# A change to a kernel

A Trainium2 kernel in raw Bass. Each change is traced through the code before it is run; then its result is given, and at the end why.

## The inputs

The reference program's inputs, by name, type and shape:

~~~text
x: float32 [4, 512, 512]
ctx_512: float32 [4, 512, 128]
L0_attn_Wq: float32 [512, 1024]
L0_attn_Wk: float32 [512, 1024]
L0_attn_Wv: float32 [512, 2048]
L0_attn_Wg: float32 [512, 2048]
L0_attn_Ws: float32 [512, 1024]
L0_attn_Wo: float32 [2048, 512]
L0_attn_g_norm_weight: float32 [128]
L0_ffn_gate_w: float32 [1408, 512]
L0_ffn_up_w: float32 [1408, 512]
L0_ffn_down_w: float32 [512, 1408]
L0_ffn_gate_s: float32 [1408]
L0_ffn_up_s: float32 [1408]
L0_ffn_down_s: float32 [512]
~~~

## The kernel

This version passes the check below. Parts that the changes do not touch are left out, as marked.

~~~python
import concourse.bass as bass
from concourse import mybir
from contextlib import ExitStack
F32 = mybir.dt.float32
F32R = mybir.dt.float32r
ALU = mybir.AluOpType
ACT = mybir.ActivationFunctionType
AX = mybir.AxisListType
P = 128
B = 4
T = 512
D = 512
KT = D // P
TT = T // P
NTT = B * TT
EPS = 1e-5
PAIRS = 8
DK = 64
DV = 128
NSTEP = PAIRS * B
QK_SCALE = DK ** -0.5
CLAMP = 32.0
PROJ = 7
S, VG, Q, K = 0, 1, 5, 6
CHUNKS = [[(0, 0, 0)], [(1, 0, P)], [(3, P, 2 * P), (2, 0, 2 * P)]]
CHUNK_AT = [0, 512, 896]
CHUNK_LEN = [512, 384, 384]
KEY_AT = [0, 512, 896, 896 + 2 * P]
CAUSAL = 1280
QH = 32
KVH = 8
# ... lines 32 to 38 stand in the diff
IC = INTER // P
def wait(eng, sem, value):
    if isinstance(value, int) and value <= 0:
        return
    eng.wait_ge(sem, value)
def mm3(pe, out, w, x, start, stop):
    (w_hi, w_lo), (x_hi, x_lo) = w, x
    pe.matmul(out, w_lo, x_hi, start=start, stop=False)
    pe.matmul(out, w_hi, x_lo, start=False, stop=False)
    return pe.matmul(out, w_hi, x_hi, start=False, stop=stop)
class Norm:
    def __init__(self, ctx, nc, name, acc, slots):
        self.nc, self.acc = nc, acc
        self.stats = ctx.enter_context(nc.sbuf_tensor(name + "_stats", [P, slots, TT, 6], F32))
        self.mv = ctx.enter_context(nc.sbuf_tensor(name + "_mv", [P, slots, TT, 2], F32))
        self.rstd = ctx.enter_context(nc.sbuf_tensor(name + "_rstd", [P, slots, TT], F32))
        self.eps = ctx.enter_context(nc.sbuf_tensor(name + "_eps", [P, TT], F32))
        self.minus_half = ctx.enter_context(nc.sbuf_tensor(name + "_minus_half", [P, TT], F32))
        self.const_ready = ctx.enter_context(nc.semaphore(name + "_const"))
        self.stats_ready = ctx.enter_context(nc.semaphore(name + "_stats_ready"))
        self.mv_ready = ctx.enter_context(nc.semaphore(name + "_mv_ready"))
        self.var_ready = ctx.enter_context(nc.semaphore(name + "_var_ready"))
        self.rstd_ready = ctx.enter_context(nc.semaphore(name + "_rstd_ready"))
        self.done = ctx.enter_context(nc.semaphore(name + "_done"))
    def constants(self):
        self.nc.gpsimd.memset(self.eps[:, :], EPS).then_inc(self.const_ready, 1)
        self.nc.gpsimd.memset(self.minus_half[:, :], -0.5).then_inc(self.const_ready, 1)
    def rows(self, b, t):
        return self.acc[:, bass.ds(b * TT + t, 1), :].rearrange("p o d -> p (o d)")
    def statistics(self, b, slot):
        for t in range(TT):
            last = self.nc.vector.bn_stats(self.stats[:, slot, t, :], self.rows(b, t))
        last.then_inc(self.stats_ready, 1)
    def aggregate(self, slot):
        for t in range(TT):
            last = self.nc.vector.bn_aggr(self.mv[:, slot, t, :], self.stats[:, slot, t, :])
        last.then_inc(self.mv_ready, 1)
    def inverse_deviation(self, pool, slot, turn):
        nc = self.nc
        pool.wait_ge(self.mv_ready, turn + 1)
        nc.gpsimd.tensor_tensor(self.rstd[:, slot, :], self.mv[:, slot, :, 1], self.eps[:, :], ALU.add)\
            .then_inc(self.var_ready, 1)
        pool.wait_ge(self.var_ready, turn + 1)
        nc.gpsimd.tensor_tensor(self.rstd[:, slot, :], self.rstd[:, slot, :], self.minus_half[:, :], ALU.pow)\
            .then_inc(self.rstd_ready, 1)
    def apply(self, dve, b, slot, turn):
        dve.wait_ge(self.rstd_ready, turn + 1)
        for t in range(TT):
            a = self.rows(b, t)
            self.nc.vector.tensor_scalar(a, a, self.mv[:, slot, t, 0:1], self.rstd[:, slot, t:t + 1],
                                         ALU.subtract, ALU.mult).then_inc(self.done, 1)
def phase_attention(nc, x, Wq, Wk, Wv, Wg, Ws, Wo, gw, acc, ident, norm):
    with ExitStack() as ctx:
        def sb(name, shape, dt=F32):
            return ctx.enter_context(nc.sbuf_tensor("a_" + name, shape, dt))
        def sem(name):
            return ctx.enter_context(nc.semaphore("a_" + name))
# ... lines 96 to 134 left out
        ps = ctx.enter_context(nc.psum_tensor("a_ps", [P, 8, 512], F32))
# ... lines 136 to 140 left out
        HALF = [slice(0, DK), slice(DK, P)]
# ... lines 142 to 145 left out
        const_ready = sem("const_ready")
# ... lines 147 to 205 left out
        def at(n, k):
            return isinstance(n, int) and n == k
        block = ctx.enter_context(nc.Block())
        def load_projections(sp, p):
            for w, m in enumerate((Ws, Wq, Wk)):
                sp.dma_start(raw_qks[:, :, w, :],
                             m[:, bass.ts(p, P)].rearrange("(k p) c -> p k c", p=P)).then_inc(raw_qks_in, 16)
            for w, m in enumerate((Wv, Wg)):
                sp.dma_start(raw_vg[:, :, w, :],
                             m[:, bass.ts(p, 2 * DV)].rearrange("(k p) c -> p k c", p=P)).then_inc(raw_vg_in, 16)
        def load_output(sp, p):
            sp.wait_ge(qks_ready, p + 1)
            sp.dma_start(raw_wo, Wo[bass.ts(p, 2 * DV), :].rearrange("(k p) c -> p k c", p=P)).then_inc(raw_wo_in, 16)
        @block.sync
        def _(sp):
            for b in range(B):
                sp.dma_start(acc[:, TT * b:TT * (b + 1), :],
                             x[b].rearrange("(t p) d -> p t d", p=P)).then_inc(x_in[b], 16)
                if b == 0:
                    load_projections(sp, 0)
            sp.dma_start(gw_half[:, :], gw.rearrange("(p o) -> p o", o=1)).then_inc(gw_in, 16)
            load_output(sp, 0)
            with sp.Fori(1, PAIRS) as p:
                sp.wait_ge(wo_ready, p)
                sp.wait_ge(vg_ready, p)
                load_projections(sp, p)
                load_output(sp, p)
        @block.gpsimd
        def _(pool):
# ... lines 235 to 241 left out
            pool.wait_ge(norm.const_ready, 2)
            nc.gpsimd.affine_select(out=ident[:, :], in_=ident[:, :], compare_op=ALU.not_equal, fill=1.0, base=0,
                                    pattern=[[-1, P]], channel_multiplier=1).then_inc(const_ready, 1)
            for m in (0, 2):
                nc.gpsimd.affine_select(out=mask[:, m, :], in_=mask[:, m, :], compare_op=ALU.is_ge, fill=0.0,
                                        base=0, pattern=[[1, P]], channel_multiplier=-1).then_inc(const_ready, 1)
            def split(raw, hi, lo, hi_ready, ready, k):
                nc.gpsimd.tensor_tensor(hi, raw, zero[:, :, :].broadcast_to(raw.shape), ALU.add).then_inc(hi_ready, 1)
                pool.wait_ge(hi_ready, k)
                nc.gpsimd.tensor_tensor(lo, raw, hi.bitcast(F32), ALU.subtract).then_inc(ready, 1)
# ... lines 252 to 268 left out
            def step(n, p, j, first, last):
# ... lines 270 to 307 left out
        def _(pe):
            def transpose4(bank, blocks):
                for i, src in enumerate(blocks):
                    last = pe.transpose(bank[:, i * P:(i + 1) * P], src, ident[:, :])
                return last
            def transpose_x(b):
                pe.wait_ge(x_in[b], 16)
                for k in range(KT):
                    wait(pe, xlo_ready, b * KT + k - 1)
                    transpose4(ch[k % 2], [acc[:, TT * b + t, k * P:(k + 1) * P] for t in range(TT)])\
                        .then_inc(xt_done, 1)
            def project(m, i, b, pair):
                bank = pj[(b + i) % 2]
                if i == S:
                    wait(pe, right_ready, 2 * m)
                    pe.wait_ge(qks_ready, pair + 1)
                elif i == VG:
                    wait(pe, left_ready, 2 * m)
                    pe.wait_ge(vg_ready, pair + 1)
                elif i == VG + 1:
# ... lines 328 to 330 left out
                for k in range(KT):
                    if i in (S, Q, K):
                        w = (S, Q, K).index(i)
                        mm = mm3(pe, bank, (qks_hi[:, k, w, :], qks_lo[:, k, w, :]),
                                 (xT_hi[:, k, b * T:(b + 1) * T], xT_lo[:, k, b * T:(b + 1) * T]), k == 0, k == KT - 1)
                    else:
                        t = b * T + (i - VG) * P
                        mm = mm3(pe, bank, (xT_hi[:, k, t:t + P], xT_lo[:, k, t:t + P]),
                                 (vg_hi[:, k, :], vg_lo[:, k, :]), k == 0, k == KT - 1)
                mm.then_inc(proj_done, 1)
            def chunks(n, which):
                for c in range(3):
                    for h in range(2):
# ... lines 344 to 346 left out
                        elif c == 2:
                            pe.wait_ge(chunk_act, 4 * n + 2 * which + h + 1)
                        for i, col, first in CHUNKS[c]:
                            out = bank[:, col:col + T - first]
                            pe.matmul(out, left[:, h, i * P:(i + 1) * P], right_hi[:, h, first:T],
                                      start=True, stop=False)
                            mm = pe.matmul(out, left[:, h, i * P:(i + 1) * P], right_lo[:, h, first:T],
                                           start=False, stop=True)
                        mm.then_inc(chunk_done, 1)
# ... lines 356 to 359 left out
            def project_out(n, pair):
                pe.wait_ge(wo_ready, pair + 1)
                wait(pe, oTlo_ready, 2 * n)
                for t in range(TT):
                    if t >= 2:
                        wait(pe, added, 4 * (n - 1) + t - 1)
                    for h in range(2):
                        mm = mm3(pe, ob[t % 2], (oT_hi[:, h, t * P:(t + 1) * P], oT_lo[:, h, t * P:(t + 1) * P]),
                                 (wo_hi[:, h, :], wo_lo[:, h, :]), h == 0, h == 1)
                    mm.then_inc(wo_done, 1)
            def slots(n):
                pe.wait_ge(masked, 4 * n + 2)
                pe.wait_ge(chunk_dve, 8 * n + 4)
                for i in range(TT):
                    for h in range(2):
                        mm = pe.matmul(okb[DK * h:DK * (h + 1), i * P:T], e[:, i, DK * h:DK * (h + 1)],
                                       causal[:, h, KEY_AT[i]:KEY_AT[i] + T - i * P],
                                       start=(i == 0), stop=(i == TT - 1))
                mm.then_inc(okT_done, 1)
            def values(n, j):
# ... lines 380 to 383 left out
                for t in range(TT):
                    for h in range(2):
                        for i in range(t + 1):
                            at = KEY_AT[i] + (t - i) * P
                            c = (2 * (t % 2) + h) * P
                            mm = pe.matmul(ob[t // 2][:, c:c + P], causal[:, h, at:at + P],
                                           v[:, j % 2, i, h * DV:(h + 1) * DV], start=(i == 0), stop=(i == t))
                    if t % 2:
                        mm.then_inc(o_done, 1)
# ... lines 393 to 396 left out
            def step(n, p, j, first, last):
# ... lines 398 to 407 left out
                if not first:
# ... lines 409 to 416 left out
                if not first:
# ... lines 418 to 431 left out
            pe.wait_ge(const_ready, 1)
# ... lines 433 to 444 left out
        def _(act):
            def high_x(b):
                for k in range(KT):
                    act.wait_ge(xt_done, b * KT + k + 1)
                    nc.scalar.copy(xT_hi[:, k, b * T:(b + 1) * T], ch[k % 2]).then_inc(xhi_ready, 1)
            def high_left(src):
                for h in range(2):
                    nc.scalar.copy(left[HALF[h], h, :], src[HALF[h], :]).then_inc(left_hi_ready, 1)
            def high_right(src):
                for h in range(2):
                    for half in (h, 1 - h):
                        nc.scalar.copy(right_hi[HALF[half], h, :], src[HALF[h], :]).then_inc(right_hi_ready, 1)
            def copy_proj(m, i, b):
# ... lines 458 to 461 left out
                elif i == K:
                    high_left(bank)
                elif i == S:
                    act.wait_ge(clip_done, m + 1)
                    nc.scalar.activation(eT[:, :], eT[:, :], ACT.Exp).then_inc(eT_ready, 1)
                else:
                    nc.scalar.copy(v[:, b % 2, i - VG, :], bank[:, 0:2 * DV]).then_inc(v_ready, 1)
# ... lines 469 to 471 left out
            def copy_chunk0(n, which):
                for h in range(2):
                    wait(act, chunk_done, 12 * n + 6 * which + h + 1)
                    nc.scalar.copy(causal[:, h, 0:CHUNK_LEN[0]], ch[h]).then_inc(chunk_act, 1)
# ... lines 476 to 480 left out
            def copy_e(m):
                act.wait_ge(e_done, m + 1)
                wait(act, sq_done, 2 * m)
                nc.scalar.copy(e[:, :, :].rearrange("p i c -> p (i c)"), tb).then_inc(e_ready, 1)
            def step(n, p, j, first, last):
# ... lines 486 to 494 left out
                if not first:
# ... lines 496 to 527 left out
        def _(dve):
            def low_x(b):
                for k in range(KT):
                    dve.wait_ge(xhi_ready, b * KT + k + 1)
                    nc.vector.tensor_tensor(xT_lo[:, k, b * T:(b + 1) * T], ch[k % 2],
                                            xT_hi[:, k, b * T:(b + 1) * T].bitcast(F32), ALU.subtract)\
                        .then_inc(xlo_ready, 1)
            def low_left(src, turn):
                for h in range(2):
                    dve.wait_ge(left_hi_ready, 2 * turn + h + 1)
                    nc.vector.tensor_tensor(left[HALF[1 - h], h, :], src[HALF[h], :],
                                            left[HALF[h], h, :].bitcast(F32), ALU.subtract).then_inc(left_ready, 1)
            def low_right(src, turn):
                for h in range(2):
                    dve.wait_ge(right_hi_ready, 4 * turn + 2 * h + 2)
                    for half in (h, 1 - h):
                        low = nc.vector.tensor_tensor(right_lo[HALF[half], h, :], src[HALF[h], :],
                                                      right_hi[HALF[h], h, :].bitcast(F32), ALU.subtract)
# ... lines 546 to 569 left out
            def low_oT(n):
                for h in range(2):
                    wait(dve, oThi_ready, 2 * (n - 1) + h + 1)
                    nc.vector.scalar_tensor_tensor(out=oT_lo[:, h, :], in0=ob[h],
                                                   scalar=gw_half[:, 0:1], in1=oT_hi[:, h, :].bitcast(F32),
                                                   op0=ALU.mult, op1=ALU.subtract).then_inc(oTlo_ready, 1)
            def add_out(n, b):
                for t in range(TT):
                    wait(dve, wo_done, 4 * (n - 1) + t + 1)
                    a = acc[:, TT * b + t, :]
# ... lines 580 to 585 left out
            def step(n, p, j, first, last):
                b1 = (j + 1) % B
                norm_now = at(p, PAIRS - 1) and j > 0
# ... lines 589 to 593 left out
                if not first:
# ... lines 595 to 604 left out
                nc.vector.tensor_tensor(pv, scores,
                                        mx[:, :].rearrange("p (g o) -> p g o", o=1).broadcast_to([P, 2 * TT, DK]),
                                        ALU.subtract).then_inc(sub_ready, 1)
# ... lines 608 to 613 left out
                if not first:
                    add_out(n, (j - 1) % B)
                dve.wait_ge(pvT_done, n + 1)
                nc.vector.tensor_tensor(wT, okb, rz[:, :], ALU.mult).then_inc(wT_ready, 1)
                dve.wait_ge(sum_ready, n + 1)
                nc.vector.reciprocal(rs[:, :], rowsum[:, :]).then_inc(rs_ready, 1)
                dve.wait_ge(wT_ready, n + 1)
                low_right(wT, 2 * n + 1)
                if norm_now:
                    statistics(n, j - 1)
                if not last:
                    gating(n + 1, VG + 2, b1)
                    gating(n + 1, VG + 3, b1)
                mask_chunks(n, 1)
                if norm_now:
                    norm.apply(dve, j - 1, j - 1, j - 1)
                if not last:
                    low_right(pj[(b1 + Q) % 2], 2 * n + 2)
                    low_left(pj[(b1 + K) % 2], 2 * n + 2)
                for half in range(2):
                    dve.wait_ge(sq_done, 2 * n + half + 1)
                    nc.vector.tensor_tensor(og[:, 4 * half:4 * half + 4, :].rearrange("p g c -> p (g c)"), ob[half],
                                            gate[:, j % 2, 2 * half:2 * half + 2, :].rearrange("p t c -> p (t c)"),
                                            ALU.mult).then_inc(og_ready, 1)
                if not last:
                    inverse_z(n + 1)
            low_x(0)
            clip(0, 0)
            for i in range(4):
                gating(0, VG + i, 0)
                if i == 0:
                    low_x(1)
            low_right(pj[Q % 2], 0)
            low_left(pj[K % 2], 0)
            inverse_z(0)
            dve.wait_ge(const_ready, 3)
            each_pair(dve, step)
            low_oT(NSTEP)
            add_out(NSTEP, B - 1)
            statistics(NSTEP, B - 1)
            norm.apply(dve, B - 1, B - 1, B - 1)
def phase_cross(nc, ctx_in, acc, ident, norm):
    with ExitStack() as ctx:
        def sb(name, shape, dt=F32):
            return ctx.enter_context(nc.sbuf_tensor("x_" + name, shape, dt))
        def sem(name):
            return ctx.enter_context(nc.semaphore("x_" + name))
        xrows = sb("xrows", [P, 2, TT, P])
# ... lines 662 to 668 stand in the diff
        nm = sb("nm", [P, 2, TT, 2, 4])
        mhl = sb("mhl", [P, 2, TT, 2, 2, 4])
        mT = sb("mT", [16, 2, T])
        avs = sb("avs", [P, 2, T])
        rec = sb("rec", [P, 2, TT, 4])
        avn = sb("avn", [P, 2, TT, 4, DH])
        zero = sb("zero", [P, 1])
        ps = ctx.enter_context(nc.psum_tensor("x_ps", [P, 8, 512], F32))
        mxb = [ps[:, 0, :], ps[:, 1, :]]
# ... lines 678 to 686 stand in the diff
        opsT_ready = sem("opsT_ready")
        max_done = sem("max_done")
        max_read = sem("max_read")
        mhi_ready = sem("mhi_ready")
        mhl_ready = sem("mhl_ready")
        mT_done = sem("mT_done")
        mT_ready = sem("mT_ready")
        mrow_in = sem("mrow_in")
        score_done = sem("score_done")
        exp_done = sem("exp_done")
        av_done = sem("av_done")
        avs_ready = sem("avs_ready")
        avT_done = sem("avT_done")
        rec_ready = sem("rec_ready")
        avn_ready = sem("avn_ready")
        added = sem("added")
        block = ctx.enter_context(nc.Block())
        def each_batch(eng, body):
            body(0, True, False)
            with eng.Fori(1, B - 1) as b:
                body(b, False, False)
            body(B - 1, False, True)
        @block.sync
        def _(sp):
            def put_max_rows(u, q):
                sp.wait_ge(mT_ready, u + 1)
                for par in range(2):
                    for part in range(2):
                        sp.dma_start(qs[ROWS * par + MAXROW + part:ROWS * par + MAXROW + part + 1, q, :, :].bitcast(F32),
# ... lines 716 to 725 stand in the diff
            put_max_rows(0, 0)
            def body(b, first, last):
                for q in range(4):
                    if not (last and q == 3):
                        put_max_rows(b * 4 + q + 1, (q + 1) % 4)
                    if not last:
                        get_rows(b * 4 + q + 4, b + 1, q)
            each_batch(sp, body)
# ... lines 734 to 785 stand in the diff
                for q in range(4):
                    u = b * 4 + q
                    if not (last and q == 3):
                        split_max(u + 1, (q + 1) % 4)
                    if not (last and q >= 1):
                        operands(u + 3, b if q == 0 else b + 1, (q + 3) % 4)
                    if q == 0 and not first:
                        norm.inverse_deviation(pool, 0, B + b - 1)
            each_batch(pool, body)
            norm.inverse_deviation(pool, 0, 2 * B - 1)
        @block.tensor
        def _(pe):
# ... lines 798 to 816 stand in the diff
                              start=True, stop=True).then_inc(max_done, 1)
            def transpose_max(u, q):
                pe.wait_ge(mhl_ready, u + 1)
                for t in range(TT):
                    mm = pe.transpose(trb[0:16, t * P:(t + 1) * P],
                                      mhl[:, q % 2, t].rearrange("p a b c -> p (a b c)"), ident[:, :])
                mm.then_inc(mT_done, 1)
            def scores(u, q, s):
                g, t, pair = s // 8, s // 2 % 4, s % 2
                if s == 0:
                    pe.wait_ge(mrow_in, 64 * (u + 1))
                wait(pe, exp_done, 16 * u + s - 1)
                for par in range(2):
# ... lines 830 to 843 stand in the diff
                pe.wait_ge(avs_ready, 2 * u + g + 1)
                for t in range(TT):
                    mm = pe.transpose(trb[:, t * P:(t + 1) * P], avs[:, g, t * P:(t + 1) * P], ident[:, :])
                mm.then_inc(avT_done, 1)
            for u in range(2):
# ... lines 849 to 856 stand in the diff
                for q in range(4):
                    u = b * 4 + q
                    for s in range(16):
                        scores(u, q, s)
# ... lines 861 to 882 stand in the diff
                                pe.wait_ge(opsT_ready, TILES * (u + 3))
                            transpose_max(u + 1, (q + 1) % 4)
                        if s == 13:
                            if last and q == 3:
                                wait(pe, avn_ready, 2 * u)
                            else:
# ... lines 889 to 909 stand in the diff
                for i in range(TILES):
                    copy_operand(u, u, i)
            copy_max(0, 0)
            def body(b, first, last):
                for q in range(4):
# ... lines 915 to 930 stand in the diff
        @block.vector
        def _(dve):
            def reduce_max(u, q, i):
                if i == 0:
                    wait(dve, mhl_ready, u - 1)
                for par in range(2):
                    dve.wait_ge(max_done, 32 * u + 2 * i + par + 1)
                    nc.vector.tensor_reduce(nm[:, q % 2, i % 4, par, i // 4:i // 4 + 1], mxb[par], AX.X, ALU.max,
                                            negate=True).then_inc(max_read, 1)
            def normalise(u, g):
                dve.wait_ge(avT_done, 2 * u + g + 1)
                rows = trb.rearrange("p (t h c) -> p t h c", t=TT, h=4)
                nc.vector.reciprocal(rec[:, g, :, :], rows[:, :, :, DH]).then_inc(rec_ready, 1)
                dve.wait_ge(rec_ready, 2 * u + g + 1)
                nc.vector.tensor_tensor(avn[:, g], rows[:, :, :, 0:DH],
                                        rec[:, g].rearrange("p t (h o) -> p t h o", o=1).broadcast_to([P, TT, 4, DH]),
                                        ALU.mult).then_inc(avn_ready, 1)
            def add(u, b, q, g):
# ... lines 949 to 954 stand in the diff
                for q in range(4):
                    u = b * 4 + q
# ... lines 957 to 977 stand in the diff
                        if s == 14:
                            add(u, b, q, 0)
            each_batch(dve, body)
            normalise(UNITS - 1, 1)
            add(UNITS - 1, B - 1, 3, 1)
            dve.wait_ge(added, 2 * UNITS)
            norm.statistics(B - 1, 0)
            dve.wait_ge(norm.stats_ready, 2 * B)
            norm.aggregate(0)
            norm.apply(dve, B - 1, 0, 2 * B - 1)
def phase_ffn(nc, gate_w, up_w, down_w, gate_s, up_s, down_s, out, acc, ident, norm):
    with ExitStack() as ctx:
        def sb(name, shape, dt=F32):
            return ctx.enter_context(nc.sbuf_tensor("f_" + name, shape, dt))
        def sem(name):
            return ctx.enter_context(nc.semaphore("f_" + name))
        xT_hi = sb("xT_hi", [P, KT, B * T], F32R)
        xT_lo = sb("xT_lo", [P, KT, B * T], F32R)
        raw_gu = sb("raw_gu", [P, 2, D])
        raw_down = sb("raw_down", [P, KT, P])
        down = sb("down", [P, KT, P])
        gu_hi = sb("gu_hi", [P, 2, D], F32R)
        gu_lo = sb("gu_lo", [P, 2, D], F32R)
        down_hi = sb("down_hi", [P, D], F32R)
        down_lo = sb("down_lo", [P, D], F32R)
        gs_half = sb("gs_half", [P, IC])
        us = sb("us", [P, IC])
        both = sb("both", [P, IC])
        ds = sb("ds", [P, KT])
        half = sb("half", [P, IC])
        now = sb("now", [P, 2])
        h = sb("h", [P, 2, T])
        h_hi = sb("h_hi", [P, 2, T], F32R)
        h_lo = sb("h_lo", [P, 2, T], F32R)
        ps = ctx.enter_context(nc.psum_tensor("f_ps", [P, 8, 512], F32))
        gub = [[ps[:, 0, :], ps[:, 1, :]], [ps[:, 2, :], ps[:, 3, :]]]
        dnb = [ps[:, 4, :], ps[:, 5, :]]
        trb = [ps[:, 6, :], ps[:, 7, :]]
        scales_in = sem("scales_in")
        half_ready = sem("half_ready")
        scales_ready = sem("scales_ready")
        raw_gu_in = sem("raw_gu_in")
        raw_down_in = sem("raw_down_in")
        down_scaled = sem("down_scaled")
        scale_now = sem("scale_now")
        xt_done = sem("xt_done")
# ... lines 1024 to 1047 left out
        def _(sp):
            def load(c):
                for w, m in enumerate((gate_w, up_w)):
                    sp.dma_start(raw_gu[:, w, :], m[bass.ts(c, P), :]).then_inc(raw_gu_in, 16)
                sp.dma_start(raw_down[:, :, :],
                             down_w[:, bass.ts(c, P)].rearrange("(k p) i -> p k i", p=P)).then_inc(raw_down_in, 16)
            load(0)
            sp.dma_start(gs_half[:, :], gate_s.rearrange("(c p) -> p c", p=P), allow_slow_non_contiguous=True).then_inc(scales_in, 16)
            sp.dma_start(us[:, :], up_s.rearrange("(c p) -> p c", p=P), allow_slow_non_contiguous=True).then_inc(scales_in, 16)
            sp.dma_start(ds[:, :], down_s.rearrange("(c p) -> p c", p=P), allow_slow_non_contiguous=True).then_inc(scales_in, 16)
            with sp.Fori(1, IC) as c:
                sp.wait_ge(guT_done, 2 * c)
                sp.wait_ge(down_scaled, c)
                load(c)
            for b in range(B):
                sp.wait_ge(norm.done, TT * (2 * B + b + 1))
                sp.dma_start(out[b].rearrange("(t p) d -> p t d", p=P),
                             acc[:, TT * b:TT * (b + 1), :]).then_inc(stored, 16)
            sp.wait_ge(stored, 16 * B)
        @block.gpsimd
        def _(pool):
# ... lines 1069 to 1074 left out
            def scale_down(c):
                pool.wait_ge(raw_down_in, 16 * (c + 1))
                wait(pool, downT_done, c)
                nc.gpsimd.tensor_tensor(down[:, :, :], raw_down[:, :, :],
                                        ds[:, :].rearrange("p (k o) -> p k o", o=1).broadcast_to([P, KT, P]),
                                        ALU.mult).then_inc(down_scaled, 1)
            def low_h(v, b):
                pool.wait_ge(h_hi_ready, v + 1)
                nc.gpsimd.tensor_tensor(h_lo[:, b % 2, :], h[:, b % 2, :], h_hi[:, b % 2, :].bitcast(F32),
                                        ALU.subtract).then_inc(h_lo_ready, 1)
            scale_down(0)
            def body(c, first, last):
# ... lines 1087 to 1094 left out
        def _(pe):
            def transpose_gu(c):
                pe.wait_ge(raw_gu_in, 32 * (c + 1))
                for w in range(2):
# ... lines 1099 to 1102 left out
                    for k in range(KT):
                        mm = pe.transpose(trb[w][:, k * P:(k + 1) * P], raw_gu[:, w, k * P:(k + 1) * P], ident[:, :])
                    mm.then_inc(guT_done, 1)
            def transpose_down(c):
                pe.wait_ge(down_scaled, c + 1)
                pe.wait_ge(gu_lo_ready, 2 * c + 1)
                for k in range(KT):
                    mm = pe.transpose(trb[0][:, k * P:(k + 1) * P], down[:, k, :], ident[:, :])
                mm.then_inc(downT_done, 1)
            def gate_up(v, c, b):
                pe.wait_ge(gu_lo_ready, 2 * c + 2)
                wait(pe, h_ready, v - 1)
                for w in range(2):
                    for k in range(KT):
                        mm = mm3(pe, gub[b % 2][w],
                                 (gu_hi[:, w, k * P:(k + 1) * P], gu_lo[:, w, k * P:(k + 1) * P]),
                                 (xT_hi[:, k, b * T:(b + 1) * T], xT_lo[:, k, b * T:(b + 1) * T]), k == 0, k == KT - 1)
                    mm.then_inc(gu_done, 1)
            def project_down(v, c, b):
                pe.wait_ge(down_lo_ready, c + 1)
                pe.wait_ge(h_lo_ready, v + 1)
                for t in range(TT):
                    wait(pe, added, 4 * v + t - 1)
                    s = slice(t * P, (t + 1) * P)
                    mm3(pe, dnb[t % 2], (h_hi[:, b % 2, s], h_lo[:, b % 2, s]), (down_hi[:, :], down_lo[:, :]),
                        True, True).then_inc(down_done, 1)
            def transpose_x(b):
                for k in range(KT):
# ... lines 1131 to 1134 left out
                    for t in range(TT):
                        mm = pe.transpose(trb[k % 2][:, t * P:(t + 1) * P], acc[:, TT * b + t, k * P:(k + 1) * P],
                                          ident[:, :])
                    mm.then_inc(xt_done, 1)
# ... lines 1139 to 1143 left out
            def body(c, first, last):
                for b in range(B):
                    v = c * B + b
                    if first and b < B - 1:
# ... lines 1148 to 1158 left out
        def _(act):
            def high_gu(c):
                for w in range(2):
                    act.wait_ge(guT_done, 2 * c + w + 1)
                    nc.scalar.copy(gu_hi[:, w, :], trb[w]).then_inc(gu_hi_ready, 1)
            def high_down(c):
                act.wait_ge(downT_done, c + 1)
                wait(act, down_done, 16 * c)
                nc.scalar.copy(down_hi[:, :], trb[0]).then_inc(down_hi_ready, 1)
# ... lines 1168 to 1173 left out
            def high_h(v, b):
                act.wait_ge(h_ready, v + 1)
                wait(act, down_done, 4 * (v - 1))
                nc.scalar.copy(h_hi[:, b % 2, :], h[:, b % 2, :]).then_inc(h_hi_ready, 1)
            def high_x(b):
                for k in range(KT):
                    act.wait_ge(xt_done, b * KT + k + 1)
                    nc.scalar.copy(xT_hi[:, k, b * T:(b + 1) * T], trb[k % 2]).then_inc(xhi_ready, 1)
# ... lines 1182 to 1186 left out
            def body(c, first, last):
                for b in range(B):
                    v = c * B + b
                    if first and b < B - 1:
# ... lines 1191 to 1201 left out
        def _(dve):
            def low_gu(c):
                for w in range(2):
                    dve.wait_ge(gu_hi_ready, 2 * c + w + 1)
                    nc.vector.tensor_tensor(gu_lo[:, w, :], trb[w], gu_hi[:, w, :].bitcast(F32), ALU.subtract)\
                        .then_inc(gu_lo_ready, 1)
            def low_down(c):
                dve.wait_ge(down_hi_ready, c + 1)
                nc.vector.tensor_tensor(down_lo[:, :], trb[0], down_hi[:, :].bitcast(F32), ALU.subtract)\
# ... lines 1211 to 1219 left out
            def take_scales(c):
                nc.vector.tensor_copy(now[:, 0:1], gs_half[:, bass.ds(c, 1)])
                nc.vector.tensor_copy(now[:, 1:2], both[:, bass.ds(c, 1)]).then_inc(scale_now, 1)
            def add_out(v, b):
                for t in range(TT):
                    dve.wait_ge(down_done, 4 * v + t + 1)
                    a = acc[:, TT * b + t, :]
                    nc.vector.tensor_tensor(a, a, dnb[t % 2], ALU.add).then_inc(added, 1)
            def low_x(b):
                for k in range(KT):
                    dve.wait_ge(xhi_ready, b * KT + k + 1)
                    nc.vector.tensor_tensor(xT_lo[:, k, b * T:(b + 1) * T], trb[k % 2],
                                            xT_hi[:, k, b * T:(b + 1) * T].bitcast(F32), ALU.subtract)\
# ... lines 1233 to 1239 left out
            def body(c, first, last):
                for b in range(B):
                    v = c * B + b
                    if first and b < B - 1:
# ... lines 1244 to 1260 left out
def decoder_layer(nc, x, ctx_in, Wq, Wk, Wv, Wg, Ws, Wo, gw, gate_w, up_w, down_w, gate_s, up_s, down_s, out):
    with ExitStack() as ctx:
        acc = ctx.enter_context(nc.sbuf_tensor("acc", [P, NTT, D], F32))
        ident = ctx.enter_context(nc.sbuf_tensor("ident", [P, P], F32))
        norm = Norm(ctx, nc, "norm", acc, B)
        phase_attention(nc, x, Wq, Wk, Wv, Wg, Ws, Wo, gw, acc, ident, norm)
        phase_cross(nc, ctx_in, acc, ident, norm)
        phase_ffn(nc, gate_w, up_w, down_w, gate_s, up_s, down_s, out, acc, ident, norm)
# ... lines 1269 to 1289 left out
~~~

## The check

Each version is built for the chip and then run in the instruction-level simulator with its race detector on. The run must end, and the outputs must be finite and agree with the reference within bounds. A version can fail by a data race, a semaphore race, a deadlock, NaN or inf, wrong values, a read of memory that it has not written, or a refusal by the build. The simulator fills memory that was never written with NaN and refuses most reads of bytes that still belong to an earlier tile.

## Change 1, to the kernel above

~~~diff
--- before.py
+++ after.py
@@ -32,7 +32,7 @@
 DH = 16
 X_SCALE = DH ** -0.5
 ROWS = 64
-TILES = 8
+TILES = 5
 MAXROW = 3 * DH
 UNITS = B * 4
 INTER = 1408
@@ -662,7 +662,7 @@
         krows = sb("krows", [P, 2, TT, 2 * DH])
         cv = sb("cv", [P, 4, TT, 2, 32])
         xq = sb("xq", [P, 2, TT, 8, ROWS])
-        kn = sb("kn", [P, 2, TT, 2, 2, 2, ROWS])
+        kn = sb("kn", [P, 2, TT, 2, ROWS])
         qs = sb("qs", [P, 4, 4, T], F32R)
         ks = sb("ks", [P, 4, 2, 2, T], F32R)
         prob = sb("prob", [P, 4, 2, T])
@@ -678,9 +678,13 @@
         exb = [ps[:, 2:4, :], ps[:, 4:6, :]]
         avb = ps[:, 6, :]
         trb = ps[:, 7, :]
+        HALF = [slice(0, ROWS), slice(ROWS, P)]
         rows_in = [sem(f"rows_in{i}") for i in range(2)]
+        keys_in = [sem(f"keys_in{i}") for i in range(2)]
         cleared = sem("cleared")
         const_ready = sem("const_ready")
+        halves_clear = sem("halves_clear")
+        values_ready = sem("values_ready")
         ops_hi = sem("ops_hi")
         ops_ready = sem("ops_ready")
         opsT_done = sem("opsT_done")
@@ -716,10 +720,11 @@
                                      mT[8 * par + 4 * part:8 * par + 4 * part + 4, q % 2, :]).then_inc(mrow_in, 16)
             def get_rows(u, b, q):
                 wait(sp, ops_ready, u - 1)
-                sp.dma_start(xrows[:, q % 2, :, :], acc[:, bass.ds(b * TT, TT), P * q:P * (q + 1)])\
-                    .then_inc(rows_in[q % 2], 16)
+                if not (isinstance(u, int) and u < 3):
+                    sp.dma_start(xrows[:, q % 2, :, :], acc[:, bass.ds(b * TT, TT), P * q:P * (q + 1)])\
+                        .then_inc(rows_in[q % 2], 16)
                 sp.dma_start(krows[:, q % 2, :, :], keys[:, bass.ds(b * TT, TT), 2 * DH * q:2 * DH * (q + 1)])\
-                    .then_inc(rows_in[q % 2], 16)
+                    .then_inc(keys_in[q % 2], 16)
             keys = ctx_in.rearrange("b (t p) d -> p (b t) d", p=P)
             for q in range(4):
                 get_rows(q, 0, q)
@@ -734,52 +739,57 @@
         @block.gpsimd
         def _(pool):
             nc.gpsimd.memset(zero[:, :], 0.0).then_inc(cleared, 1)
-            nc.gpsimd.memset(xq[:, :, :, :, :], 0.0).then_inc(cleared, 1)
-            nc.gpsimd.memset(kn[:, :, :, :, :, :, :], 0.0).then_inc(cleared, 1)
-            nc.gpsimd.memset(cv[:, :, :, :, :], 0.0).then_inc(cleared, 1)
-            pool.wait_ge(cleared, 4)
-            for s in range(2):
-                for c in range(2):
-                    nc.gpsimd.memset(kn[:, s, :, :, c, c, MAXROW:MAXROW + 2].rearrange("p t h m -> p (t h) m"), 1.0)\
-                        .then_inc(const_ready, 1)
-            nc.gpsimd.memset(cv[:, :, :, :, DH:DH + 1].rearrange("p q t h c -> p (q t h) c"), 1.0).then_inc(const_ready, 1)
-            pool.wait_ge(const_ready, 5)
-            def copy(out, in_):
+            for buf in range(2):
+                nc.gpsimd.memset(xq[:, buf, :, :, MAXROW:ROWS].rearrange("p t h r -> p (t h) r"), 0.0).then_inc(cleared, 1)
+                nc.gpsimd.memset(kn[:, buf, :, :, MAXROW + 2:ROWS].rearrange("p t g r -> p (t g) r"), 0.0)\
+                    .then_inc(cleared, 1)
+                nc.gpsimd.memset(kn[:, buf, :, :, MAXROW:MAXROW + 2].rearrange("p t g r -> p (t g) r"), 1.0)\
+                    .then_inc(cleared, 1)
+            pool.wait_ge(cleared, 7)
+            def plus_zero(out, in_):
                 z = zero[:, :]
                 for _ in range(len(in_.shape) - 2):
                     z = z.rearrange("p (o z) -> p o z", o=1) if len(z.shape) == 2 else \
                         z.rearrange("p a (o z) -> p a o z", o=1)
                 return nc.gpsimd.tensor_tensor(out, in_, z.broadcast_to(in_.shape), ALU.add)
+            def rounded(out, in_):
+                return plus_zero(out.bitcast(F32R), in_)
             def operands(u, b, q):
                 wait(pool, opsT_done, TILES * (u - 1))
-                pool.wait_ge(rows_in[q % 2], 32 * (2 * b + q // 2 + 1))
-                rows = xrows[:, q % 2].rearrange("p t (h c) -> p t h c", c=DH)
+                pool.wait_ge(keys_in[q % 2], 16 * (2 * b + q // 2 + 1))
+                if isinstance(u, int) and u < 3:
+                    rows = acc[:, 0:TT, P * q:P * (q + 1)]
+                else:
+                    pool.wait_ge(rows_in[q % 2], 16 * (2 * b + q // 2 + 1 - (2 - q % 2)))
+                    rows = xrows[:, q % 2]
+                rows = rows.rearrange("p t (h c) -> p t h c", c=DH)
                 x = xq[:, q % 2]
                 keys = krows[:, q % 2].rearrange("p t (h c) -> p t h c", c=DH)
                 k = kn[:, q % 2]
-                wait(pool, av_done, 16 * (u - 3))
-                copy(cv[:, q, :, :, 0:DH], keys)
-                copy(x[:, :, :, 0:DH].bitcast(F32R), rows)
-                copy(x[:, :, :, DH:2 * DH].bitcast(F32R), rows)
-                for c in range(2):
-                    copy(k[:, :, :, c, c, 0:DH].bitcast(F32R), keys)
-                    last = copy(k[:, :, :, c, c, 2 * DH:3 * DH].bitcast(F32R), keys)
-                last.then_inc(ops_hi, 1)
+                rounded(x[:, :, :, 0:DH], rows)
+                rounded(x[:, :, :, DH:2 * DH], rows)
+                rounded(k[:, :, :, 0:DH], keys)
+                rounded(k[:, :, :, 2 * DH:3 * DH], keys).then_inc(ops_hi, 1)
                 pool.wait_ge(ops_hi, u + 1)
                 nc.gpsimd.tensor_tensor(x[:, :, :, 2 * DH:3 * DH].bitcast(F32R), rows, x[:, :, :, 0:DH], ALU.subtract)
-                for c in range(2):
-                    last = nc.gpsimd.tensor_tensor(k[:, :, :, c, c, DH:2 * DH].bitcast(F32R), keys,
-                                                   k[:, :, :, c, c, 0:DH], ALU.subtract)
-                last.then_inc(ops_ready, 1)
+                nc.gpsimd.tensor_tensor(k[:, :, :, DH:2 * DH].bitcast(F32R), keys, k[:, :, :, 0:DH], ALU.subtract)\
+                    .then_inc(ops_ready, 1)
+                wait(pool, av_done, 8 * (u - 3))
+                plus_zero(cv[:, q, :, :, 0:DH], keys).then_inc(values_ready, 1)
             def split_max(u, q):
                 pool.wait_ge(max_read, 32 * (u + 1))
                 wait(pool, mT_done, u - 1)
                 m = mhl[:, q % 2]
-                copy(m[:, :, :, 0, :].bitcast(F32R), nm[:, q % 2]).then_inc(mhi_ready, 1)
+                rounded(m[:, :, :, 0, :], nm[:, q % 2]).then_inc(mhi_ready, 1)
                 pool.wait_ge(mhi_ready, u + 1)
                 nc.gpsimd.tensor_tensor(m[:, :, :, 1, :].bitcast(F32R), nm[:, q % 2], m[:, :, :, 0, :], ALU.subtract)\
                     .then_inc(mhl_ready, 1)
             for q in range(3):
+                if q == 1:
+                    nc.gpsimd.memset(cv[:, :, :, :, DH + 1:32].rearrange("p q t g c -> p (q t g) c"), 0.0)\
+                        .then_inc(const_ready, 1)
+                    nc.gpsimd.memset(cv[:, :, :, :, DH:DH + 1].rearrange("p q t g c -> p (q t g) c"), 1.0)\
+                        .then_inc(const_ready, 1)
                 operands(q, 0, q)
             split_max(0, 0)
             def body(b, first, last):
@@ -798,19 +808,15 @@
             def transpose_operands(u, q, i):
                 if i == 0:
                     pe.wait_ge(ops_ready, u + 1)
-                g, c = i // 4, i % 4
                 for t in range(TT):
-                    if c < 2:
-                        src = kn[:, q % 2, t, g, c, :, :].rearrange("p c r -> p (c r)")
-                    else:
-                        h = 4 * g + 2 * (c - 2)
-                        src = xq[:, q % 2, t, h:h + 2, :].rearrange("p h r -> p (h r)")
+                    src = kn[:, q % 2, t, :, :] if i == 0 else xq[:, q % 2, t, 2 * (i - 1):2 * i, :]
+                    src = src.rearrange("p h r -> p (h r)")
                     mm = pe.transpose(trb[:, t * P:(t + 1) * P], src, ident[:, :])
                 mm.then_inc(opsT_done, 1)
             def max_scores(u, q, i):
                 tile, st = i // 4, i % 4
                 if st == 0:
-                    pe.wait_ge(opsT_ready, TILES * u + 4 * (tile // 2) + tile % 2 + 3)
+                    pe.wait_ge(opsT_ready, TILES * u + tile + 2)
                 for par in range(2):
                     wait(pe, max_read, 32 * u + 2 * i + par - 1)
                     pe.matmul(mxb[par], qs[:, q, tile, st * P:(st + 1) * P], ks[:, q, tile // 2, par, :],
@@ -830,14 +836,15 @@
                     mm = pe.matmul(exb[s % 2][:, par, :], ks[:, q, g, par, t * P:(t + 1) * P],
                                    qs[:, q, 2 * g + pair, :], start=True, stop=True)
                 mm.then_inc(score_done, 1)
-            def weighted(u, b, q, s):
-                g, t, pair = s // 8, s // 2 % 4, s % 2
-                pe.wait_ge(exp_done, 16 * u + s + 1)
+            def weighted(u, q, s):
+                g, t = s // 8, s // 2 % 4
+                pe.wait_ge(exp_done, 16 * u + s + 2)
+                if s == 0:
+                    pe.wait_ge(values_ready, u + 1)
                 if s % 8 == 0:
                     wait(pe, avs_ready, 2 * u + g)
-                for par in range(2):
-                    c = 32 * (2 * pair + par)
-                    mm = pe.matmul(avb[c:c + 32, :], cv[:, q, t, g, :], prob[:, s % 4, par, :],
+                for i in range(4):
+                    mm = pe.matmul(avb[32 * i:32 * (i + 1), :], cv[:, q, t, g, :], prob[:, (s + i // 2) % 4, i % 2, :],
                                    start=(t == 0), stop=(t == TT - 1))
                 mm.then_inc(av_done, 1)
             def transpose_weighted(u, g):
@@ -849,8 +856,10 @@
                 for i in range(TILES):
                     wait(pe, opsT_ready, TILES * u + i)
                     transpose_operands(u, u, i)
+                pe.wait_ge(halves_clear, 2 * u + 2)
                 for i in range(16 if u == 0 else 8):
                     max_scores(u, u, i)
+            pe.wait_ge(const_ready, 2)
             pe.wait_ge(opsT_ready, 2 * TILES)
             transpose_max(0, 0)
             def body(b, first, last):
@@ -861,22 +870,22 @@
                         ahead = 1 if s < 8 else 2
                         if not (last and q + ahead > 3):
                             max_scores(u + ahead, (q + ahead) % 4, (s + 8) % 16)
-                        if s:
-                            weighted(u, b, q, s - 1)
-                        elif not (first and q == 0):
-                            weighted(u - 1, b if q else b - 1, (q - 1) % 4, 15)
-                        if s == 1 and not (first and q == 0):
+                        if s % 2 and s > 1:
+                            weighted(u, q, s - 3)
+                        elif s == 1 and not (first and q == 0):
+                            weighted(u - 1, (q - 1) % 4, 14)
+                        if s == 3 and not (first and q == 0):
                             wait(pe, avn_ready, 2 * u - 1)
                             wait(pe, mT_ready, u + 1)
                             transpose_weighted(u - 1, 1)
-                        if 2 <= s < 2 + TILES and not (last and q > 1):
-                            if s == 2:
+                        if 4 <= s < 4 + TILES and not (last and q > 1):
+                            if s == 4:
                                 wait(pe, avn_ready, 2 * u)
                                 wait(pe, mT_ready, u + 1)
                             else:
-                                pe.wait_ge(opsT_ready, TILES * (u + 2) + s - 2)
-                            transpose_operands(u + 2, (q + 2) % 4, s - 2)
-                        if s == 11 and not (last and q == 3):
+                                pe.wait_ge(opsT_ready, TILES * (u + 2) + s - 4)
+                            transpose_operands(u + 2, (q + 2) % 4, s - 4)
+                        if s == 10 and not (last and q == 3):
                             if last and q > 1:
                                 wait(pe, avn_ready, 2 * u)
                             else:
@@ -889,21 +898,26 @@
                                 pe.wait_ge(mT_ready, u + 2)
                             transpose_weighted(u, 0)
             each_batch(pe, body)
-            weighted(UNITS - 1, B - 1, 3, 15)
+            weighted(UNITS - 1, 3, 14)
             pe.wait_ge(avn_ready, 2 * UNITS - 1)
             transpose_weighted(UNITS - 1, 1)
         @block.scalar
         def _(act):
             def copy_operand(u, q, i):
                 act.wait_ge(opsT_done, TILES * u + i + 1)
-                g, c = i // 4, i % 4
-                nc.scalar.copy(ks[:, q, g, c, :] if c < 2 else qs[:, q, 2 * g + c - 2, :], trb).then_inc(opsT_ready, 1)
+                if i == 0:
+                    for g in range(2):
+                        for c in range(2):
+                            last = nc.scalar.copy(ks[HALF[c], q, g, c, :], trb[HALF[g], :])
+                else:
+                    last = nc.scalar.copy(qs[:, q, i - 1, :], trb)
+                last.then_inc(opsT_ready, 1)
             def copy_max(u, q):
                 act.wait_ge(mT_done, u + 1)
                 wait(act, mrow_in, 64 * (u - 1))
                 nc.scalar.copy(mT[:, q % 2, :], trb[0:16, :]).then_inc(mT_ready, 1)
             def copy_weighted(u, g):
-                act.wait_ge(av_done, 16 * u + 8 * g + 8)
+                act.wait_ge(av_done, 8 * u + 4 * g + 4)
                 wait(act, avT_done, 2 * u + g - 1)
                 nc.scalar.copy(avs[:, g, :], avb).then_inc(avs_ready, 1)
             for u in range(2):
@@ -915,16 +929,17 @@
                     u = b * 4 + q
                     for s in range(16):
                         act.wait_ge(score_done, 16 * u + s + 1)
-                        wait(act, av_done, 16 * u + s - 3)
+                        if s % 2 == 0:
+                            wait(act, av_done, 8 * u + s // 2 - 1)
                         nc.scalar.activation(prob[:, s % 4, :, :], exb[s % 2], ACT.Exp, scale=X_SCALE)\
                             .then_inc(exp_done, 1)
-                        if s == 0 and not (first and q == 0):
+                        if s == 2 and not (first and q == 0):
                             copy_weighted(u - 1, 1)
-                        if 2 <= s < 2 + TILES and not (last and q > 1):
-                            copy_operand(u + 2, (q + 2) % 4, s - 2)
-                        if s == 8:
+                        if 4 <= s < 4 + TILES and not (last and q > 1):
+                            copy_operand(u + 2, (q + 2) % 4, s - 4)
+                        if s == 10:
                             copy_weighted(u, 0)
-                        if s == 11 and not (last and q == 3):
+                        if s == 10 and not (last and q == 3):
                             copy_max(u + 1, (q + 1) % 4)
             each_batch(act, body)
             copy_weighted(UNITS - 1, 1)
@@ -949,6 +964,9 @@
                 dve.wait_ge(avn_ready, 2 * u + g + 1)
                 a = acc[:, bass.ds(b * TT, TT), P * q + 64 * g:P * q + 64 * (g + 1)]
                 nc.vector.tensor_tensor(a, a, avn[:, g].rearrange("p t h c -> p t (h c)"), ALU.add).then_inc(added, 1)
+            for units in (slice(0, 1), slice(1, 4)):
+                for c in range(2):
+                    nc.vector.memset(ks[HALF[1 - c], units, :, c, :].bitcast(F32), 0.0).then_inc(halves_clear, 1)
             for i in range(24):
                 reduce_max(i // 16, i // 16, i % 16)
             def body(b, first, last):
@@ -957,21 +975,21 @@
                     for s in range(16):
                         ahead = 1 if s < 8 else 2
                         norm_now = q == 0 and not first
-                        if norm_now and s == 3:
+                        if norm_now and s == 6:
                             dve.wait_ge(added, 2 * u)
-                        if norm_now and s == 4:
+                        if norm_now and s == 7:
                             dve.wait_ge(norm.stats_ready, B + b)
                         if not (last and q + ahead > 3):
                             reduce_max(u + ahead, (q + ahead) % 4, (s + 8) % 16)
-                        if s == 1 and not (first and q == 0):
+                        if s == 4 and not (first and q == 0):
                             normalise(u - 1, 1)
-                        if s == 2 and not (first and q == 0):
+                        if s == 5 and not (first and q == 0):
                             add(u - 1, b if q else b - 1, (q - 1) % 4, 1)
-                        if norm_now and s == 3:
+                        if norm_now and s == 6:
                             norm.statistics(b - 1, 0)
-                        if norm_now and s == 4:
+                        if norm_now and s == 7:
                             norm.aggregate(0)
-                        if norm_now and s == 7:
+                        if norm_now and s == 10:
                             norm.apply(dve, b - 1, 0, B + b - 1)
                         if s == 13:
                             normalise(u, 0)
~~~

### Trace

1. The diff in order.
- `TILES` goes from 8 to 5, and `kn` shrinks to `[P, 2, TT, 2, ROWS]`.
- `HALF`, `keys_in`, `halves_clear` and `values_ready` are new.
- `get_rows`: the `xrows` DMA is skipped for u < 3, and `krows` signals `keys_in`.
- Pool: memsets are split, `operands` reads `acc` for u < 3, and the `cv` copy moves behind `ops_ready` and signals `values_ready`. The `av_done` counts are halved.
- PE: five tiles are transposed. `weighted` takes pairs of steps, and slots move.
- ACT: four half copies go into `ks`; `av_done` counts and slots change.
- DVE: `ks` halves are cleared, and slots move.

2. Initialisation. `cleared` receives 1 for `zero` and 3 for each of 2 buffers, so `pool.wait_ge(cleared, 7)` is exact. In `xq`, columns 0:48 come from `operands` and 48:64 from a memset. In `kn`, 0:16, 16:32 and 32:48 come from `operands`, 48:50 are 1.0 and 50:64 are 0. `cv` has 0:16 from the copy, 16 from the 1.0 memset and 17:32 from the zero memset. PE passes `pe.wait_ge(const_ready, 2)` before any `weighted`. No unwritten column remains.

3. `ks` layout. The transpose of `kn[:, q % 2, t, :, :]` puts group g on partitions 64g to 64g+63 of `trb`. ACT copies `trb[HALF[g], :]` to `ks[HALF[c], q, g, c, :]`; DVE clears `HALF[1 - c]`. These partitions are disjoint, so memset and copy do not meet. Increments of `halves_clear` are 2 for slot 0 and 4 after slots 1 to 3; PE waits for 2 and then 4 before `max_scores`. Starts at partitions 0 and 64 on ScalarE with a PSUM source are the form `high_right` also uses. The last of four ACT copies signals; the Trainium skill calls the ScalarE queue strict FIFO. Closed.

4. Tile counts. `max_scores` for tile k needs `ks` (i = 0) and `qs` tile k (i = k+1), so `TILES * u + tile + 2` is right. Unit u+2 is transposed at s = 4..8, and its tile 0 scores start at s = 8, needing i = 0 and 1, done at s = 4 and 5. No cycle there.

5. Pairs and `prob`. `weighted(u, q, s)` with even s reads slots s%4 and (s+1)%4, after `exp_done` of 16u+s+2. Output rows 32i match pair i//2, par i%2. Pair k raises `av_done` to 8u+k+1. ACT at even s overwrites pair s/2−2, which needs 8u+s/2−1: exactly its wait. At s = 2 of unit 1 it waits for 8, signalled by `weighted(0, 0, 14)` at PE s = 1. At s = 0 it waits for 7, signalled at PE s = 15. The ending call signals 8·16 = 128, and `copy_weighted(15, 1)` waits for 120+4+4 = 128.

6. Can `avb` stall? Group 0 restarts at PE s = 3 after `avs_ready` 2u, signalled by ACT at s = 2. Group 1 restarts at s = 11 after 2u+1, signalled at ACT s = 10, which needs `av_done` 8u+4 from PE s = 9. Neither waits on a later instruction.

7. `trb` users. At PE s = 3 the waits are `avn_ready` 2u−1 and `mT_ready` u+1. At s = 4, `avn_ready` 2u comes from `normalise(u - 1, 1)` at DVE s = 4, behind a reduction whose matmuls PE issued earlier in that step. At s = 10, `opsT_ready` `TILES * (u + 3)` comes from ACT at s = 8. In the last batch `avn_ready` 2u replaces it. At s = 13, `mT_ready` u+2 covers the copy by ACT at s = 10. Every handover of that bank has its wait.

8. DMA counts. `keys_in` for unit u needs 16(u//2+1), which is `2 * b + q // 2 + 1`. `rows_in[0]` misses units 0 and 2, and `rows_in[1]` misses unit 1, hence the subtraction of 2 − q%2. Unit 3 waits for 16 on semaphore 1, unit 4 for 16 on semaphore 0, unit 5 for 32 on semaphore 1. All match. The direct reads of `acc` for units 0 to 2 finish before `add` of the same columns, since the adds depend on those operands.

9. Buffer reuse of `krows`. `get_rows(u)` has one guard, `wait(sp, ops_ready, u - 1)`, which says unit u−2's `operands` has finished. That held while the `cv` copy preceded the instruction carrying `ops_ready`. Now the low-part `tensor_tensor` on `k` carries `.then_inc(ops_ready, 1)`, and afterwards come `wait(pool, av_done, 8 * (u - 3))` and `plus_zero(cv[:, q, :, :, 0:DH], keys).then_inc(values_ready, 1)`, where `keys` is `krows[:, q % 2]`. Does anything else hold the DMA back?

10. First trips. For unit 0 the `av_done` wait is for −24 and is skipped. Pool raises `ops_ready` to 1, then reads `krows[:, 0]` for `cv[:, 0]`. SP at `get_rows(2, 0, 2)` waits for `ops_ready` ≥ 1, skips the `xrows` DMA because u < 3, and at once issues the DMA into `krows[:, 0]`. SP waits on nothing that follows the `cv` read; `values_ready` is waited on only by PE. The read and the DMA write are unordered. The same holds for unit 1: `get_rows(3, 0, 3)` needs `ops_ready` 2, while the `cv` copy of unit 1 still has to read `krows[:, 1]`. Its `xrows` DMA does not signal SP and is no barrier.

11. Middle trip. `get_rows(4)` follows `put_max_rows(0)` and `put_max_rows(1)`, which wait for `mT_ready`. That goes back through PE to `split_max(0)`, which Pool issues after `operands(2)`. In general `get_rows(u + 5)` stands behind `put_max_rows(u + 2)`, whose `split_max(u + 2)` is after `operands(u + 3)` on Pool. So later reuses are covered indirectly, up to the last one. Only the prologue is exposed.

12. Remaining places. `cv` slot reuse by unit U needs `av_done` 8(U−4)+8 = 8(U−3), as written. Norm slots: `add` at s = 5, `added` 2u at s = 6, aggregate at 7 and apply at 10 keep their order. Pool reaches `inverse_deviation` after `operands(u + 3)`, which needs only transposes of unit u+1 and `av_done` 8u from PE s = 1. No deadlock.

13. Weighing. Counts, layouts and slots agree. The remaining fault is the prologue reuse of `krows` in steps 9 and 10: the release semaphore fires before the last reader. DMA's start latency would probably keep the values right, since the small copy likely finishes first, but latency is no ordering. No semaphore path exists on any schedule, so the race detector is expected to report a DMA write of `krows` against Pool's read.

Verdict before the run: it fails with a data race (chance of passing: 8 in 100).

### Result

The version failed with a data race.

~~~text
RaceCondition: Single-core race (core 0)
WRITE(x_krows) without proper synchronization with prior op READ(x_krows) which is Pool instruction #406, but this WRITE is only synchronized with Pool instructions through #405. The current op is SDMA packets on HWDGE queue of SP (qSPDynamicHW) engines 0,1,2,3,4,5,6,7,8,9,10,11,12,13,14,15 (#55 on engine 0).
Prior Instruction I-6018 :  PL TensorTensor out=[dt.float32@x_cv_set:[[1024, 128], [32, 8], [1, 16]]] in=[dt.float32@x_krows_set:[[256, 128], [1, 128]], dt.float32@x_zero_set:[[1, 128], [0, 4], [0, 2], [0, 16]]] op=AluOpType.add  update:S[x_values_ready]++1
Current Instruction I-5849 :  SP DMACopy wait:S[x_ops_ready]>=1 out=[dt.float32@x_krows_set:[[256, 128], [32, 4], [1, 32]]] in=[dt.float32@in_ctx_512_dram_set+64:[[128, 128], [16384, 4], [1, 32]]] queue=qSPDynamicHW mode=Copy oob_is_err=True cce_op=AluOpType.bypass single_packet=False ant_dge_precooked=True  update:S[x_keys_in0]+=16
~~~

## Trying a fix

Step 10 found this fault. Pool #406 is I-6018, the `cv` copy reading `krows` and raising `values_ready`; the DMA I-5849, signalling `keys_in0`, waits only for `ops_ready` >= 1 and is ordered through Pool #405. `get_rows` has to wait for `values_ready` instead.

~~~diff
--- before.py
+++ after.py
@@ -720,5 +720,5 @@
                                      mT[8 * par + 4 * part:8 * par + 4 * part + 4, q % 2, :]).then_inc(mrow_in, 16)
             def get_rows(u, b, q):
-                wait(sp, ops_ready, u - 1)
+                wait(sp, values_ready, u - 1)
                 if not (isinstance(u, int) and u < 3):
                     sp.dma_start(xrows[:, q % 2, :, :], acc[:, bass.ds(b * TT, TT), P * q:P * (q + 1)])\
~~~

`values_ready` at u - 1 means that unit u - 2 finished its `cv` copy, the last reader of `krows`, and on Pool's queue this follows the reads before `ops_ready`. Units 0 and 1 have no `av_done` wait, so the prologue cannot stall. In the loop `get_rows(u + 4)` needs the copy of unit u + 2, already ahead of `split_max(u + 1)`. The main risk is a second fault that the early stop hid. Chance of passing: 88 in 100.

The patched version passed the check.

The run confirms that waiting in `get_rows` for the `cv` copy clears the report and that nothing later in the check fails; the patched version was not run on a chip. The patch cures the fault. It orders slightly more than the fault needs: `get_rows(3, 0, 3)` now holds its `xrows` DMA behind the `cv` copy of unit 1, which does not touch `xrows`. Keeping the `ops_ready` wait and adding the `values_ready` wait just before the `krows` DMA would order the same pair; that form was not run.

## Why change 1 failed

The rule comes from the message and the code: a DMA that rewrites a buffer and is issued by another engine than the one that last read it needs a semaphore path, direct or through other engines, from that last read of the buffer by a compute engine.

Before the change, `copy(cv[:, q, :, :, 0:DH], keys)` stood ahead of the instructions carrying `ops_hi` and `ops_ready`, so the wait in `get_rows` covered it.

On a chip the two accesses are unordered too. The Trainium skill puts HWDGE first-byte latency near 600 ns, so the short Pool read may finish first.

The trace in hindsight. The forecast was right. Steps 9 and 10 decided it, and the message names the pair of unit 0 and unit 2 that they found.

Step 7 is too wide in one clause: at s = 10 `avn_ready` 2u replaces the `opsT_ready` wait only under `if last and q > 1`, while q = 0 and 1 of the last batch still wait for `TILES * (u + 3)`.

Step 10's second instance, unit 1 against `get_rows(3, 0, 3)`, follows from the code but is not named in the message; the patch covers it as well. Step 11 holds on recount. Step 13's remark that the values would probably survive is a guess that no run tested. Step 12 says that `operands(u + 3)` "needs only" the transposes and `av_done`. That leaves out its `keys_in` and `rows_in` waits, and the `max_read` wait of the `split_max(u + 1)` ahead of it on Pool. Its conclusion of no deadlock stands. For the simulator, the pass of the patched version agrees with the counts and slot moves of steps 2 to 8 and 12, apart from the clauses corrected here.

To carry over. When a read is moved behind the instruction whose semaphore releases its source buffer, check every writer that waits on that semaphore. Do this first for the prologue trips, where other waits are skipped or have not yet been issued.
